# A change to a kernel

A Trainium2 kernel in raw Bass. Each change is traced through the code before it is run; then its result is given, and at the end why.

## The inputs

From the reference program:

~~~python
kernel_name = 'mk_xattn_ffn_d2_seqx_r8_188b6d'
~~~

The reference program's inputs, by name, type and shape:

~~~text
x: float32 [4, 256, 256]
itok_BxS_13_99985: int32 [4, 256]
ctx_2048: float32 [4, 256, 256]
L0_ffn_Wq: float32 [256, 256]
L0_ffn_Wk: float32 [256, 256]
L0_ffn_Wv: float32 [256, 256]
L0_ffn_Wo: float32 [256, 256]
L0_ffn_w_ln1: float32 [256]
L0_ffn_w_ln2: float32 [256]
L0_ffn_Wr: float32 [8, 256]
L0_ffn_Wg: float32 [8, 512, 256]
L0_ffn_Wu: float32 [8, 512, 256]
L0_ffn_Wd: float32 [8, 256, 512]
L1_xattn_w: float32 [256]
L1_xattn_u: float32 [256]
L1_ffn_w1: float32 [1024, 256]
L1_ffn_w2: float32 [256, 1024]
~~~

## The kernel

This version passes the check below. Parts that the changes do not touch are left out, as marked.

~~~python
import concourse.bass as bass
from concourse import mybir
from contextlib import ExitStack
def mixed_block_kernel(nc, x, ids, ctx_t, wqkv_t, wo_t, wr_t, wexp, ln1, ln2, decay, decay_row, bonus, w1_t, w2_t, out):
    F = mybir.dt.float32
    R = mybir.dt.float32r
    BF = mybir.dt.bfloat16
    I32 = mybir.dt.int32
    U32 = mybir.dt.uint32
    ALU = mybir.AluOpType
    ACT = mybir.ActivationFunctionType
    AX = mybir.AxisListType.X
    P = 128
    D = 256
    KC = D // P
    N = x.shape[0]
    NT = N // P
    B = 4
    S = N // B
    TB = S // P
    NE_A = ctx_t.shape[1]
    H = 16
    HD = D // H
    NE = wexp.shape[0]
    INTER = 512
    IC = INTER // P
    WE = wexp.shape[2]
# ... lines 28 to 31 left out
    EPS = 1e-5
    MAGIC = 12582912.0
    BIG = 1e30
    ctx = ExitStack()
    with ctx:
        base = ctx.enter_context(ExitStack())
        def sb(scope, name, shape, dt=F):
            return scope.enter_context(nc.sbuf_tensor(name, shape, dt))
# ... lines 40 to 46 left out
        wo = sb(base, "wo", [P, KC, D])
        wr = sb(base, "wr", [P, KC, NE])
        w1q = sb(base, "w1q", [P, KC, F1], BF)
        w2q = sb(base, "w2q", [P, FC, D], BF)
        ident = sb(base, "ident", [P, P])
# ... lines 52 to 73 left out
        neghalf = sb(base, "neghalf", [P, 1])
        stat6 = sb(base, "stat6", [P, 2, 6])
        mv = sb(base, "mv", [P, 5, NT, 2])
        rs = sb(base, "rs", [P, 5, NT])
        rs_tmp = sb(base, "rs_tmp", [P, 5, NT, 3])
        rs_qkv = sb(base, "rs_qkv", [P, NT])
        logit = sb(base, "logit", [P, NT, NE])
# ... lines 81 to 103 left out
        incl_i = sb(base, "incl_i", [P, NE], I32)
        slot_tok = sb(base, "slot_tok", [P, NSE], I32)
        wabs = sb(base, "wabs", [P, 2])
        wmean = sb(base, "wmean", [P, 2])
        wscale = sb(base, "wscale", [P, 2])
# ... lines 109 to 116 stand in the diff
        w2_raw = we_hi[:, WE + KC * F1:WE + KC * F1 + FC * D].bitcast(F)
        scope_a = ExitStack()
        ctx_hi = sb(scope_a, "ctx_hi", [P, KC, NE_A * D], R)
        ctx_lo = sb(scope_a, "ctx_lo", [P, KC, NE_A * D], R)
        a_h = sb(scope_a, "a_h", [P, 2, D])
        a_hi = sb(scope_a, "a_hi", [P, 2, KC, P], R)
        a_lo = sb(scope_a, "a_lo", [P, 2, KC, P], R)
        a_u = sb(scope_a, "a_u", [P, 2, D])
        a_sig = sb(scope_a, "a_sig", [P, 2, D])
        a_act = sb(scope_a, "a_act", [P, 2, D])
        a_acthi = sb(scope_a, "a_acthi", [P, 2, KC, P], R)
# ... lines 128 to 147 stand in the diff
        scope_q.close()
        scope_e = ExitStack()
        o_t = sb(scope_e, "o_t", [P, H // 4, S])
        h_tok = sb(scope_e, "h_tok", [P, 2, D])
        ho_t = sb(scope_e, "ho_t", [P, 2, KC, P])
        x2_n = sb(scope_e, "x2_n", [P, 2, D])
        x2_t = sb(scope_e, "x2_t", [P, 2, KC, P])
        scope_e.close()
        scope_b.close()
# ... lines 157 to 191 left out
        bank = [ctx.enter_context(nc.psum_tensor(f"bank{i}", [P, 512], F)) for i in range(8)]
        qk_dram = nc.dram_tensor("qk_dram", (B, 2, 2, D, S), F, kind="Internal").ap()
        xn_dram = nc.dram_tensor("xn_dram", (N, D), F, kind="Internal").ap()
# ... lines 195 to 200 left out
        in_expert = [sem(f"in_expert{i}") for i in range(RING)]
        split_done = sem("split_done")
# ... lines 203 to 206 left out
        stats_in = [sem(f"stats_in{i}") for i in range(5)]
        rstd_in = [sem(f"rstd_in{i}") for i in range(5)]
# ... lines 209 to 239 left out
        pack_in = [sem(f"pack_in{b}") for b in range(B)]
        pack_ones = sem("pack_ones")
        b_v = sem("b_v")
        b_vaug = sem("b_vaug")
        s_done = sem("s_done")
        max_done = sem("max_done")
        nm_tr = sem("nm_tr")
        nm_row = sem("nm_row")
        nm_in = [sem(f"nm_in{b}") for b in range(B)]
        st_done = sem("st_done")
        exp_done = sem("exp_done")
        mask_done = sem("mask_done")
        av_done = sem("av_done")
        o_copied = sem("o_copied")
        ep_ot = sem("ep_ot")
        ep_h = sem("ep_h")
        ep_ht = sem("ep_ht")
        ep_htc = sem("ep_htc")
        ep_wo = sem("ep_wo")
        ep_xn = sem("ep_xn")
        ep_xt = sem("ep_xt")
        ep_xtc = sem("ep_xtc")
        ep_lg = sem("ep_lg")
        ep_lgc = sem("ep_lgc")
        x12_in = sem("x12_in")
        xn_out = [sem(f"xn_out{i}") for i in range(2)]
# ... lines 266 to 307 left out
        d_gr = sem("d_gr")
        d_gtr = sem("d_gtr")
        d_gtc = sem("d_gtc")
        d_down = sem("d_down")
# ... lines 312 to 338 stand in the diff
        def values_of(b):
            return ctx_sb[:, :, b * S:(b + 1) * S]
        def keys_of(b):
            return bank[KEY_BANK[b]][:, :].rearrange("p (k t) -> p k t", k=KC)
        @block.sync
        def _(sp):
            xv = x.rearrange("(i p) d -> p i d", p=P)
            sp.dma_start(x_sb[:, 0:2, :], xv[:, 0:2, :]).then_inc(in_x[0], 16)
            sp.dma_start(ctx_sb[:, :, :], ctx_t.rearrange("(k p) e f -> p k (e f)", p=P)).then_inc(in_ctx, 16)
            sp.dma_start(ids_sb[:, :], ids).then_inc(in_small, 16)
            sp.dma_start(x_sb[:, 2:NT, :], xv[:, 2:NT, :]).then_inc(in_x[1], 16)
            for dst, src in ((ln1_sb, ln1), (ln2_row, ln2.to_broadcast([P, D])), (decay_sb, decay), (w_row, decay_row), (bonus_sb, bonus)):
                sp.dma_start(dst[:, :], src).then_inc(in_small, 16)
            sp.dma_start(wqkv[:, :, :], wqkv_t.rearrange("(k p) n -> p k n", p=P)).then_inc(in_attn_w, 16)
            sp.dma_start(wo[:, :, :], wo_t.rearrange("(k p) n -> p k n", p=P)).then_inc(in_attn_w, 16)
            sp.dma_start(wr[:, :, :], wr_t.rearrange("(k p) n -> p k n", p=P)).then_inc(in_attn_w, 16)
            sp.dma_start(w1_raw.rearrange("p (k n) -> p k n", k=KC), w1_t.rearrange("k p n -> p k n")).then_inc(in_ffn_w, 16)
            sp.dma_start(w2_raw.rearrange("p (k n) -> p k n", k=FC), w2_t.rearrange("k p n -> p k n")).then_inc(in_ffn_w, 16)
# ... lines 357 to 368 stand in the diff
                    for odd in range(2):
# ... lines 370 to 376 stand in the diff
                    sp.dma_start(qk_dram[b, qk].rearrange("l (k p) n -> p l k n", p=P),
                                 qk_parts[:, qk, :, :, :].bitcast(F)).then_inc(parts_out[b], 16)
            def store_max(b):
# ... lines 380 to 400 stand in the diff
                sp.wait_ge(m_y, done + 1)
                load_expert(e)
            for i in range(NT):
                sp.wait_ge(d_out, i + 1)
                sp.dma_start(out[i * P:(i + 1) * P, :], x_out[:, i % 2, :]).then_inc(out_done[i % 2], 16)
            for u in range(2):
                sp.wait_ge(out_done[u], 16 * (NT // 2))
        @block.gpsimd
        def _(pool):
            g = nc.gpsimd
            chain = [0]
            def link(ins):
                chain[0] += 1
                ins.then_inc(pool_chain, 1)
                pool.wait_ge(pool_chain, chain[0])
            def rsqrt(kind, i):
                pool.wait_ge(stats_in[kind], i + 1)
# ... lines 418 to 421 left out
            g.affine_select(out=ident[:, :], in_=ident[:, :], compare_op=ALU.not_equal, fill=1.0,
                            base=0, pattern=[[-1, P]], channel_multiplier=1).then_inc(consts, 1)
            for i in range(2):
                rsqrt(0, i).then_inc(rstd_in[0], 1)
# ... lines 426 to 432 left out
            for i in range(2, NT):
                rsqrt(0, i).then_inc(rstd_in[0], 1)
# ... lines 435 to 452 left out
            link(g.affine_select(out=causal[:, P:2 * P], in_=causal[:, P:2 * P], compare_op=ALU.is_ge,
                                 fill=-BIG, base=0, pattern=[[-1, P]], channel_multiplier=1))
            pool.sem_inc(consts, 1)
            g.memset(k_pack[0][:, :, :].bitcast(F), 1.0).then_inc(pack_ones, 1)
# ... lines 457 to 461 left out
            for i in range(NT):
                pool.wait_ge(a_y_in, i + 1)
                link(g.tensor_tensor(x_sb[:, i, :], x_sb[:, i, :], a_y[:, i % 2, 0, :], ALU.add))
                g.tensor_tensor(x_sb[:, i, :], x_sb[:, i, :], a_y[:, i % 2, 1, :], ALU.add).then_inc(a_x, 1)
                link(rsqrt(1, i))
                link(g.tensor_tensor(rs_tmp[:, 1, i, 1:2], rs[:, 1, i:i + 1], rs[:, 1, i:i + 1], ALU.mult))
                link(g.tensor_tensor(rs_tmp[:, 1, i, 1:2], rs_tmp[:, 1, i, 1:2], mv[:, 1, i, 1:2], ALU.mult))
                link(g.tensor_scalar(rs_tmp[:, 1, i, 1:2], rs_tmp[:, 1, i, 1:2], EPS, 1.0, ALU.add, ALU.mult))
                link(g.tensor_tensor(rs_tmp[:, 1, i, 2:3], rs_tmp[:, 1, i, 1:2], neghalf[:, :], ALU.pow))
                g.tensor_tensor(rs_qkv[:, i:i + 1], rs[:, 1, i:i + 1], rs_tmp[:, 1, i, 2:3], ALU.mult)\
# ... lines 472 to 478 stand in the diff
                r = e % RING
                hi = we_hi[:, r * WE:(r + 1) * WE]
                lo = we_lo[:, r * WE:(r + 1) * WE]
# ... lines 482 to 507 stand in the diff
            for s in range(NSLOT):
                if s >= 2:
                    pool.wait_ge(xg_in[s % 2], 16 * (s // 2))
                g.indirect_dma_start(xg[:, s, :], None, xn_dram,
                                     bass.IndirectOffsetOnAxis(slot_tok[:, s:s + 1], 0)).then_inc(xg_in[s % 2], 16)
            for e in range(RING, NE):
                split_expert(e)
            pool.wait_ge(stats_in[2], NT)
            for i in range(NT):
                g.tensor_tensor(x_sb[:, i, :], x_sb[:, i, :], res[:, i, :], ALU.add).then_inc(x12_in, 1)
# ... lines 518 to 520 left out
            def gather(i):
                if i >= YB:
                    pool.wait_ge(stats_in[3], i - YB + 1)
# ... lines 524 to 527 left out
            def c_times_v(b):
# ... lines 529 to 531 left out
                if b >= 2:
                    pool.wait_ge(c_ytr, TB * (b - 1))
                g.tensor_tensor(e_v[:, b % 2, :, :], e, values_of(b), ALU.mult).then_inc(c_ev, 1)
            def d_round(step):
                if step < NT:
                    pool.wait_ge(d_inv, step + 1)
                    g.tensor_scalar(q_h[:, step % 2, :], q_h[:, step % 2, :], q_inv[:, step, 0:1], MAGIC,
                                    ALU.mult, ALU.add).then_inc(d_hr, 1)
# ... lines 540 to 568 left out
        def _(act):
# ... lines 570 to 584 left out
            def a_shares2(i):
# ... lines 586 to 588 left out
                for e in range(2):
                    last = a.activation(a_y[:, i % 2, e, :], bank[2][:, e * D:(e + 1) * D], ACT.Copy,
                                        scale=emask[:, e, i:i + 1])
                last.then_inc(a_y01, 1)
            def b_turned(i):
                act.wait_ge(b_tr, i + 1)
                a.activation(h_t[:, :, i * P:(i + 1) * P], bank[6][:, 0:D].rearrange("p (k n) -> p k n", k=KC),
                             ACT.Copy).then_inc(b_ht, 1)
            def b_high(m):
# ... lines 598 to 601 left out
                a.activation(qk_parts[:, qk, 0, :, :], bank[7][:, :].rearrange("p (k n) -> p k n", k=KC),
                             ACT.Copy, scale=(HD ** -0.5 if qk == 0 else 1.0)).then_inc(b_hi, 1)
# ... lines 604 to 607 left out
            for i in range(NT + 4):
# ... lines 609 to 613 left out
                if i < NT:
# ... lines 615 to 617 left out
                    a.activation(a_acthi[:, i % 2, :, :].rearrange("p k n -> p (k n)"), bank[5][:, 0:D],
                                 ACT.Copy).then_inc(a_hi2_in, 1)
# ... lines 620 to 622 left out
                    a_first(i + 2)
                if i < NT:
                    a_shares2(i)
                if 2 <= i < NT + 2:
                    b_turned(i - 2)
# ... lines 628 to 674 stand in the diff
                act.wait_ge(m_tr, s + 1)
                if not first:
                    act.wait_ge(m_u, s - 1)
                a.activation(xg_hi[:, u, :, :].rearrange("p k n -> p (k n)"), bank[0][:, 0:D],
                             ACT.Copy).then_inc(m_xhi, 1)
# ... lines 680 to 682 left out
            def m_ahigh(s, u):
                act.wait_ge(m_at, s + 1)
                a.activation(act_hi[:, u, :, :].rearrange("p k n -> p (k n)"), bank[5][:, :],
                             ACT.Copy).then_inc(m_ahi, 1)
            def m_result(s, u, first=False):
# ... lines 688 to 690 left out
                a.activation(y_sb[:, u, :], bank[6 + u][:, 0:D], ACT.Copy).then_inc(m_yc, 1)
# ... lines 692 to 755 left out
            def d_gelu_of(i):
# ... lines 757 to 759 left out
                for c in range(2):
                    act.wait_ge(d_up, 2 * i + c + 1)
                    a.activation(q_g[:, i % 3, c * 512:(c + 1) * 512], bank[2 + c][:, :], ACT.Gelu,
                                 scale=q_deq[:, i, 0:1]).then_inc(d_gelu, 1)
# ... lines 764 to 778 left out
        def _(dve):
            v = nc.vector
            chain = [0]
            def link(ins):
                chain[0] += 1
                ins.then_inc(dve_chain, 1)
                dve.wait_ge(dve_chain, chain[0])
# ... lines 786 to 858 left out
            def b_norm(i):
                dve.wait_ge(rstd_in[1], i + 1)
# ... lines 861 to 864 left out
            def b_low(m):
                qk = m % 2
                dve.wait_ge(b_hi, m + 1)
                v.scalar_tensor_tensor(qk_parts[:, qk, 1, :, :], bank[7][:, :].rearrange("p (k n) -> p k n", k=KC),
                                       HD ** -0.5 if qk == 0 else 1.0, qk_parts[:, qk, 0, :, :].bitcast(F),
                                       ALU.mult, ALU.subtract).then_inc(b_lo, 1)
            def quantise(step):
                j = step // 3
                raw, dst = ((w1_raw, w1q), (w2_raw, w2q))[j]
                if step % 3 == 0:
                    link(v.tensor_scalar(raw, raw, wscale[:, j:j + 1], MAGIC, ALU.mult, ALU.add))
                elif step % 3 == 1:
                    link(v.tensor_scalar(raw, raw, MAGIC + 1.0, MAGIC - 1.0, ALU.min, ALU.max))
                else:
                    last = v.tensor_scalar(dst[:, :, :].rearrange("p k n -> p (k n)"), raw, MAGIC, None, ALU.subtract)
                    if j == 1:
                        last.then_inc(w_quant, 1)
            def row_max(m):
                b, h = where(m)
# ... lines 884 to 893 stand in the diff
            a_low(0)
            a_low(1)
            for i in range(2, 4):
                stats(0, i, x_sb[:, i, :])
# ... lines 898 to 900 left out
            for i in range(NT + 4):
# ... lines 902 to 923 left out
                if i == 1:
                    dve.wait_ge(in_ffn_w, 32)
                    v.tensor_reduce(wabs[:, 0:1], w1_raw, AX, ALU.add, apply_absolute_value=True)
                    v.tensor_reduce(wabs[:, 1:2], w2_raw, AX, ALU.add, apply_absolute_value=True).then_inc(w_abs_in, 1)
# ... lines 928 to 931 left out
            def ep_norm(i):
                t = i % TB
                dve.wait_ge(ep_ot, i + 1)
                o = ep_banks(i)[0][:, :].rearrange("p (h c) -> p h c", h=H)
                link(v.reciprocal(rden[:, t, :], o[:, :, HD]))
                if i >= 2:
                    dve.wait_ge(ep_ht, i - 1)
                v.tensor_tensor(h_tok[:, t, :].rearrange("p (h d) -> p h d", h=H), o[:, :, 0:HD],
                                rden[:, t, :].unsqueeze(2).to_broadcast([P, H, HD]), ALU.mult).then_inc(ep_h, 1)
            def ep_add(i):
                dve.wait_ge(ep_wo, i + 1)
                link(v.tensor_tensor(res[:, i, :], ep_banks(i)[1][:, D:2 * D], res[:, i, :], ALU.add))
                link(v.bn_stats(stat6[:, i % 2, :], res[:, i, :]))
                v.bn_aggr(mv[:, 2, i, :], stat6[:, i % 2, :]).then_inc(stats_in[2], 1)
            def ep_rms(i):
                dve.wait_ge(rstd_in[2], i + 1)
                if i >= 2:
                    dve.wait_ge(ep_xt, i - 1)
                    dve.wait_ge(xn_out[i % 2], 16 * (i // 2))
                v.scalar_tensor_tensor(x2_n[:, i % 2, :], res[:, i, :], rs[:, 2, i:i + 1], ln2_row[:, :],
# ... lines 952 to 988 stand in the diff
                last = v.tensor_copy(sel_f[:, c, :], top8i[:, :, c])
            link(last)
            for c in range(2):
                last = v.tensor_tensor(onehot[:, c, :, :], iota_e[:, :, :],
                                       sel_f[:, c, :].unsqueeze(2).to_broadcast([P, NT, NE]), ALU.is_equal)
            link(last)
            v.tensor_tensor(picked[:, 0:NT, :], onehot[:, 0, :, :], onehot[:, 1, :, :], ALU.add).then_inc(picked_in, 1)
# ... lines 996 to 1016 left out
            for c in range(2):
# ... lines 1018 to 1021 left out
                v.tensor_tensor(slot_val[:, c, :, :], slot_eq[:, c, :, :],
                                tok_no[:, :].unsqueeze(2).to_broadcast([P, NT, NSE]), ALU.mult).then_inc(route_oh, 1)
# ... lines 1024 to 1100 left out
            def c_result(i):
                dve.wait_ge(c_guess, i + 1)
                r, low = c_rec[:, i % 2, :], c_low[:, i % 2, :]
# ... lines 1104 to 1161 left out
        def _(pe):
            t_ = nc.tensor
# ... lines 1164 to 1167 left out
            def transpose_d(dst, src, chunks=KC, idt=None):
                for k in range(chunks):
                    last = t_.transpose(dst[:, k * P:(k + 1) * P], src[:, k * P:(k + 1) * P],
                                        ident[:, :] if idt is None else idt)
                return last
# ... lines 1173 to 1207 left out
            def b_product(n):
# ... lines 1209 to 1214 left out
                pe.wait_ge(b_ht, TB * (b + 1))
                for m in range(KC):
                    for k in range(KC):
                        last = t_.matmul(bank[7][:, m * S:(m + 1) * S],
                                         wqkv[:, k, qk * D + m * P:qk * D + (m + 1) * P],
                                         h_t[:, k, b * S:(b + 1) * S], start=(k == 0), stop=(k == KC - 1))
                last.then_inc(b_qk, 1)
            def score_rows(m):
                b, h = where(m)
                if h == 0:
                    pe.wait_ge(pack_in[b], 192)
# ... lines 1226 to 1233 stand in the diff
                last.then_inc(s_done, 1)
            a_first(0)
            a_first(1)
            for c in range(2):
                a_upper(0, c)
            for i in range(NT + 4):
# ... lines 1240 to 1253 left out
                if i == 2:
                    pe.wait_ge(w_abs_in, 1)
                    pe.wait_ge(consts, 2)
                    t_.matmul(bank[7][:, 0:2], ones_f[:, :], wabs[:, :], start=True, stop=True).then_inc(w_tot, 1)
# ... lines 1258 to 1264 left out
                for m in heads[2:]:
                    score_rows(m)
            def v_proj(b):
                for t in range(TB):
                    for k in range(KC):
                        last = t_.matmul(bank[1][:, t * D:(t + 1) * D], h_t[:, k, b * S + t * P:b * S + (t + 1) * P],
                                         wqkv[:, k, 2 * D:3 * D], start=(k == 0), stop=(k == KC - 1))
                last.then_inc(b_v, 1)
# ... lines 1273 to 1363 stand in the diff
            for i in range(NT):
                reps = NT - i
                last = t_.matmul(bank[1][:, (i + 1) * NE:(NT + 1) * NE].rearrange("p (i e) -> p i e", i=reps),
                                 ones_b[:, :], picked[:, i:i + 1, :].to_broadcast([P, reps, NE]),
# ... lines 1368 to 1444 left out
            def c_keys(i):
                b, tt = i // TB, i % TB
                dst = keys_of(b)
# ... lines 1448 to 1454 left out
            def c_result(i):
# ... lines 1456 to 1462 left out
                for j, (st, now) in enumerate(((q_st, e_now), (p_st, e_v))):
                    for k in range(KC):
                        dst = bank[i % 2][:, (1 - j) * D + k * P:(1 - j) * D + (k + 1) * P]
# ... lines 1466 to 1519 left out
def kernel(**inputs):
# ... lines 1521 to 1525 left out
    P, D = 128, 256
    x = arr("x")
    wg, wu, wd = arr("L0_ffn_Wg"), arr("L0_ffn_Wu"), arr("L0_ffn_Wd")
    NE, INTER = wg.shape[0], wg.shape[1]
# ... lines 1530 to 1560 left out
~~~

## The check

Each version is built for the chip and then run in the instruction-level simulator with its race detector on. The run must end, and the outputs must be finite and agree with the reference within bounds. A version can fail by a data race, a semaphore race, a deadlock, NaN or inf, wrong values, a read of memory that it has not written, or a refusal by the build. The simulator fills memory that was never written with NaN and refuses most reads of bytes that still belong to an earlier tile. The race detector takes semaphore waits and drains, with what follows from them, as order. Queue order serves between TensorE's matmuls and transposes, except in the row-tile case below; on another engine it does not order a compute instruction's write after an earlier compute instruction's read, whatever the distance. It also counts as data races, when nothing orders them, two engines on one PSUM bank and 32-partition quadrant, reads included; two matmuls from different row tiles of one tiling mode into one bank and quadrant; and two Pool instructions in which different Q7 cores both read or both write the same 16 partitions, the cores being counted from each operand's start partition. A wait on an engine's compute instruction covers its earlier compute instructions. Most reads of SBUF or PSUM bytes last written under another tensor's name are refused, padding included.

## Change 1, to the kernel above

~~~diff
--- before.py
+++ after.py
@@ -109,8 +109,14 @@
         YB = 4
         yc = sb(base, "yc", [P, YB, 2, D])
         hc = sb(base, "hc", [P, 2, D])
+        RING = 3
+        scope_p = ExitStack()
+        ring_hi = sb(scope_p, "ring_hi", [P, (RING - 1) * WE])
+        q_pack2 = sb(scope_p, "q_pack2", [P, H // 2, S], R)
+        ring_lo = sb(scope_p, "ring_lo", [P, RING * WE - H // 2 * S])
+        k_pack2 = sb(scope_p, "k_pack2", [P, H // 2, S], R)
+        scope_p.close()
         scope_w = ExitStack()
-        RING = 3
         we_hi = sb(scope_w, "we_hi", [P, RING * WE], R)
         we_lo = sb(scope_w, "we_lo", [P, RING * WE], R)
         w1_raw = we_hi[:, WE:WE + KC * F1].bitcast(F)
@@ -128,20 +134,23 @@
         a_actlo = sb(scope_a, "a_actlo", [P, 2, KC, P], R)
         a_y = sb(scope_a, "a_y", [P, 2, 2, D])
         scope_a.close()
-        CLEAR = 832
+        CLEAR = 832 - 4 * 3 * P
+        E_RING = 8
         scope_b = ExitStack()
         q_pack1 = sb(scope_b, "q_pack1", [P, H // 2, S], R)
         k_pack1 = sb(scope_b, "k_pack1", [P, H // 2, S], R)
-        E_sb = sb(scope_b, "E_sb", [P, 4, 3 * P])
+        E_sb = sb(scope_b, "E_sb", [P, E_RING, 3 * P])
         v_aug = sb(scope_b, "v_aug", [P, 2, TB, H, 2 * HD])
         junk = sb(scope_b, "junk", [P, 2, 3 * P], BF)
         negmax = sb(scope_b, "negmax", [P, 2, TB, H])
         negmax_t = sb(scope_b, "negmax_t", [H, S], R)
         rden = sb(scope_b, "rden", [P, 2, H])
-        clear = sb(scope_b, "clear", [P, CLEAR])
+        if CLEAR > 0:
+            clear = sb(scope_b, "clear", [P, CLEAR])
         q_pack0 = sb(scope_b, "q_pack0", [P, H // 2, S], R)
         k_pack0 = sb(scope_b, "k_pack0", [P, H // 2, S], R)
-        q_pack, k_pack = (q_pack0, q_pack1), (k_pack0, k_pack1)
+        q_pack = (q_pack0, q_pack1, q_pack2, q_pack0)
+        k_pack = (k_pack0, k_pack1, k_pack2, k_pack0)
         scope_q = ExitStack()
         qk_parts = sb(scope_q, "qk_parts", [P, 2, 2, KC, S], R)
         xn_b = sb(scope_q, "xn_b", [P, 2, D])
@@ -312,27 +321,38 @@
         d_out = sem("d_out")
         out_done = [sem(f"out_done{i}") for i in range(2)]
         block = ctx.enter_context(nc.Block())
-        NSTEP = B * H
-        S_FIRST, S_END = 3, 13
-        NM_STEP = 14
-        V_STEP = 11
+        NP = B * H // 2
+        HP = H // 2
+        ROWS = [[8, 9], [10], [11, 12], [13], [14, 15], [16], [17, 18], [19], [20, 21], [22], [23], [],
+                [24, 25], [26], [27, 28], [29], [30, 31]] + [[]] * (NP + HP - 17)
+        NM_AT = {6: 1, 11: 2, 18: 3}
         FIRST_HEADS = [0] * NT + [3, 6, 9, 12, H]
         W_PIECES = 4
-        AV_LAG = 3
-        EP_OT = [3, 5]
-        EP_HT = [6, 8]
-        EP_WO = [7, 9]
-        EP_XT = [11, 14]
-        EP_LG = [13, 15]
+        V_AT = 1
+        QUANT_AT = 2 * HP
+        SPLIT_AT = [2 * HP, 3 * HP]
+        EP_OT = [1, 2]
+        EP_HT = [2, 3]
+        EP_WO = [3, 4]
+        EP_RMS = [4, 5]
+        EP_XT = [5, 6]
+        EP_LG = [6, 7]
         def ep_banks(i):
             return (bank[2], bank[3]) if i == NT - 1 else (bank[0], bank[1])
-        def next_heads(h):
-            upto = [min(max(g - S_FIRST, 0) * H // (S_END - S_FIRST), H) for g in (h, h + 1)]
-            return range(*upto)
+        def x2_bank(i):
+            return ep_banks(i)[i % 2]
+        def row_banks(b):
+            return bank[0:2] if b == 0 else bank[2:4]
         def first_heads(i):
             return range(FIRST_HEADS[i], FIRST_HEADS[i + 1])
         def where(n):
             return n // H, n % H
+        def ep_tiles(m, at):
+            b, hp = m // HP, m % HP
+            return [(b - 1) * TB + t for t in range(TB) if b >= 1 and hp == at[t]]
+        def quad_at(m):
+            g = m // 2 - 1
+            return g if m % 2 == 0 and 0 <= g < NP // 2 else None
         KEY_BANK = [4, 5, 7, 3]
         EXP_BANK = [6, 2, 6, 2]
         G_LAG = 2
@@ -357,12 +377,12 @@
             def load_expert(e):
                 r = e % RING
                 sp.dma_start(we_lo[:, r * WE:(r + 1) * WE].bitcast(F), wexp[e]).then_inc(in_expert[r], 16)
-            for e in range(RING):
+            for e in range(RING - 1):
                 load_expert(e)
             def load_pack(b):
                 sp.wait_ge(parts_out[b], 32)
-                if b >= 2:
-                    sp.wait_ge(st_done, H * (b - 1))
+                if b == 3:
+                    sp.wait_ge(st_done, H)
                 else:
                     sp.wait_ge(pack_ones, b + 1)
                 for qk, pack, order in ((0, q_pack, (0, 1, 0)), (1, k_pack, (0, 0, 1))):
@@ -370,7 +390,7 @@
                         for c, part in enumerate(order):
                             r0 = 64 * odd + HD * c
                             src = qk_dram[b, qk, part].rearrange("(j o d) n -> o d j n", o=2, d=HD)[odd]
-                            sp.dma_start(pack[b % 2][r0:r0 + HD, :, :].bitcast(F), src).then_inc(pack_in[b], 16)
+                            sp.dma_start(pack[b][r0:r0 + HD, :, :].bitcast(F), src).then_inc(pack_in[b], 16)
             def store_parts(b):
                 for qk in range(2):
                     sp.wait_ge(b_lo, 2 * b + qk + 1)
@@ -380,21 +400,29 @@
                 sp.wait_ge(nm_row, b + 1)
                 for odd in range(2):
                     r0 = 64 * odd + 3 * HD
-                    sp.dma_start(q_pack[b % 2][r0:r0 + 1, :, :].bitcast(F), negmax_t[odd:H:2, :].bitcast(F)).then_inc(nm_in[b], 16)
+                    sp.dma_start(q_pack[b][r0:r0 + 1, :, :].bitcast(F), negmax_t[odd:H:2, :].bitcast(F)).then_inc(nm_in[b], 16)
+            def store_x2(i):
+                sp.wait_ge(ep_xn, i + 1)
+                sp.dma_start(xn_dram[i * P:(i + 1) * P, :], x2_n[:, i % 2, :]).then_inc(xn_out[i % 2], 16)
             store_parts(0)
             load_pack(0)
             for b in range(1, B):
                 store_parts(b)
             load_pack(1)
-            for b in range(B + 1):
-                if b < B:
-                    store_max(b)
-                if 1 <= b < B - 1:
-                    load_pack(b + 1)
-                for i in range((b - 1) * TB, b * TB):
-                    if i >= 0:
-                        sp.wait_ge(ep_xn, i + 1)
-                        sp.dma_start(xn_dram[i * P:(i + 1) * P, :], x2_n[:, i % 2, :]).then_inc(xn_out[i % 2], 16)
+            load_pack(2)
+            store_max(0)
+            store_max(1)
+            load_pack(3)
+            store_max(2)
+            for i in range(TB):
+                store_x2(i)
+            store_max(3)
+            for i in range(TB, 2 * TB):
+                store_x2(i)
+            sp.wait_ge(st_done, 3 * H)
+            load_expert(RING - 1)
+            for i in range(2 * TB, NT):
+                store_x2(i)
             sp.wait_ge(route_pos, 1)
             for e in range(RING, NE):
                 done = sp.value_load(incl_i[0:1, e - RING:e - RING + 1], min_val=0, max_val=NSLOT)
@@ -472,7 +500,8 @@
                     .then_inc(rstd_in[1], 1)
             pool.wait_ge(a_down, 2 * NT)
             pool.wait_ge(stats_in[1], NT)
-            g.memset(k_pack[1][:, :, :].bitcast(F), 1.0).then_inc(pack_ones, 1)
+            for i in range(1, 3):
+                g.memset(k_pack[i][:, :, :].bitcast(F), 1.0).then_inc(pack_ones, 1)
             for i in range(2):
                 g.memset(v_aug[:, i, :, :, :], 1.0).then_inc(pack_ones, 1)
             def split_expert(e):
@@ -482,26 +511,25 @@
                 pool.wait_ge(in_expert[r], 16 * (e // RING + 1))
                 link(g.tensor_scalar(hi, lo.bitcast(F), 1.0, 0.0, ALU.mult, ALU.add))
                 g.tensor_tensor(lo, lo.bitcast(F), hi.bitcast(F), ALU.subtract).then_inc(split_done, 1)
-            for n in range(NSTEP + H):
-                b, h = where(n)
-                if n < NSTEP:
-                    pool.wait_ge(exp_done, n + 1)
-                    diag = E_sb[:, n % 4, :]
-                    g.affine_select(out=diag[:, 0:P], in_=diag[:, 0:P], compare_op=ALU.is_ge, fill=0.0,
-                                    base=0, pattern=[[1, P]], channel_multiplier=-1)
-                    g.affine_select(out=diag[:, 2 * P:3 * P], in_=diag[:, 2 * P:3 * P], compare_op=ALU.is_ge,
-                                    fill=0.0, base=0, pattern=[[1, P]], channel_multiplier=-1)\
-                        .then_inc(mask_done, 1)
-                if b >= 1:
-                    for t in range(TB):
-                        if h == EP_WO[t] + 1:
-                            i = (b - 1) * TB + t
-                            pool.wait_ge(stats_in[2], i + 1)
-                            link(g.tensor_tensor(rs_tmp[:, 2, i, 1:2], mv[:, 2, i, 0:1], mv[:, 2, i, 0:1], ALU.mult))
-                            link(g.tensor_tensor(rs_tmp[:, 2, i, 1:2], rs_tmp[:, 2, i, 1:2], mv[:, 2, i, 1:2], ALU.add))
-                            link(g.tensor_scalar(rs_tmp[:, 2, i, 1:2], rs_tmp[:, 2, i, 1:2], EPS, 1.0, ALU.add, ALU.mult))
-                            g.tensor_tensor(rs[:, 2, i:i + 1], rs_tmp[:, 2, i, 1:2], neghalf[:, :], ALU.pow)\
-                                .then_inc(rstd_in[2], 1)
+            for m in range(NP + HP):
+                if m < NP:
+                    for n in (2 * m, 2 * m + 1):
+                        pool.wait_ge(exp_done, n + 1)
+                        diag = E_sb[:, n % E_RING, :]
+                        g.affine_select(out=diag[:, 0:P], in_=diag[:, 0:P], compare_op=ALU.is_ge, fill=0.0,
+                                        base=0, pattern=[[1, P]], channel_multiplier=-1)
+                        g.affine_select(out=diag[:, 2 * P:3 * P], in_=diag[:, 2 * P:3 * P], compare_op=ALU.is_ge,
+                                        fill=0.0, base=0, pattern=[[1, P]], channel_multiplier=-1)\
+                            .then_inc(mask_done, 1)
+                for i in ep_tiles(m, EP_WO):
+                    pool.wait_ge(stats_in[2], i + 1)
+                    link(g.tensor_tensor(rs_tmp[:, 2, i, 1:2], mv[:, 2, i, 0:1], mv[:, 2, i, 0:1], ALU.mult))
+                    link(g.tensor_tensor(rs_tmp[:, 2, i, 1:2], rs_tmp[:, 2, i, 1:2], mv[:, 2, i, 1:2], ALU.add))
+                    link(g.tensor_scalar(rs_tmp[:, 2, i, 1:2], rs_tmp[:, 2, i, 1:2], EPS, 1.0, ALU.add, ALU.mult))
+                    g.tensor_tensor(rs[:, 2, i:i + 1], rs_tmp[:, 2, i, 1:2], neghalf[:, :], ALU.pow)\
+                        .then_inc(rstd_in[2], 1)
+            pool.wait_ge(st_done, B * H)
+            split_expert(RING - 1)
             pool.wait_ge(route_tok, 1)
             for u in range(2):
                 pool.wait_ge(xn_out[u], 16 * (NT // 2))
@@ -628,47 +656,43 @@
             def v_copy(b):
                 act.wait_ge(b_v, b + 1)
                 if b < 2:
-                    act.wait_ge(pack_ones, 4)
+                    act.wait_ge(pack_ones, 5)
                 a.activation(v_aug[:, b % 2, :, :, 0:HD],
                              bank[1][:, :].rearrange("p (t h d) -> p t h d", t=TB, h=H), ACT.Copy).then_inc(b_vaug, 1)
             def nm_copy(b):
                 act.wait_ge(nm_tr, b + 1)
                 if b >= 1:
                     act.wait_ge(nm_in[b - 1], 32)
-                a.activation(negmax_t[:, :], bank[1][0:H, 0:S], ACT.Copy, scale=-1.0).then_inc(nm_row, 1)
+                a.activation(negmax_t[:, :], row_banks(b)[0][0:H, 0:S], ACT.Copy, scale=-1.0).then_inc(nm_row, 1)
             v_copy(0)
             nm_copy(0)
             act.wait_ge(parts_out[B - 1], 32)
-            for n in range(NSTEP + H):
-                b, h = where(n)
-                if n < NSTEP:
-                    act.wait_ge(st_done, n + 1)
-                    if n >= 4:
-                        act.wait_ge(av_done, n - 3)
-                    a.activation(E_sb[:, n % 4, :], bank[4 + n % 2][:, 0:3 * P], ACT.Exp).then_inc(exp_done, 1)
-                m = n - AV_LAG
-                if 0 <= m < NSTEP and m % 4 == 3:
-                    gidx = m // 4
-                    act.wait_ge(av_done, m + 1)
+            for m in range(NP + HP):
+                b, hp = m // HP, m % HP
+                if m < NP:
+                    for n in (2 * m, 2 * m + 1):
+                        act.wait_ge(st_done, n + 1)
+                        if n >= E_RING:
+                            act.wait_ge(av_done, n - E_RING + 1)
+                        a.activation(E_sb[:, n % E_RING, :], bank[4 + n % 2][:, 0:3 * P], ACT.Exp).then_inc(exp_done, 1)
+                if m in NM_AT:
+                    nm_copy(NM_AT[m])
+                gidx = quad_at(m)
+                if gidx is not None:
+                    act.wait_ge(av_done, 4 * (gidx + 1))
                     if gidx >= 4:
                         act.wait_ge(ep_ot, TB * (gidx // 4))
                     a.activation(o_t[:, gidx % 4, :], bank[6 + gidx % 2][:, 0:S], ACT.Copy).then_inc(o_copied, 1)
-                if n < NSTEP and b + 1 < B:
-                    if h == V_STEP:
-                        v_copy(b + 1)
-                    if h == NM_STEP:
-                        nm_copy(b + 1)
-                if b >= 1:
-                    for t in range(TB):
-                        i = (b - 1) * TB + t
-                        if h == EP_HT[t]:
-                            act.wait_ge(ep_ht, i + 1)
-                            a.activation(ho_t[:, t, :, :], ep_banks(i)[1][:, 0:D].rearrange("p (k n) -> p k n", k=KC),
-                                         ACT.Copy).then_inc(ep_htc, 1)
-                        if h == EP_XT[t]:
-                            act.wait_ge(ep_xt, i + 1)
-                            a.activation(x2_t[:, t, :, :], ep_banks(i)[0][:, 0:D].rearrange("p (k n) -> p k n", k=KC),
-                                         ACT.Copy).then_inc(ep_xtc, 1)
+                if hp == V_AT and b + 1 < B:
+                    v_copy(b + 1)
+                for i in ep_tiles(m, EP_HT):
+                    act.wait_ge(ep_ht, i + 1)
+                    a.activation(ho_t[:, i % TB, :, :], ep_banks(i)[1][:, 0:D].rearrange("p (k n) -> p k n", k=KC),
+                                 ACT.Copy).then_inc(ep_htc, 1)
+                for i in ep_tiles(m, EP_XT):
+                    act.wait_ge(ep_xt, i + 1)
+                    a.activation(x2_t[:, i % TB, :, :], x2_bank(i)[:, 0:D].rearrange("p (k n) -> p k n", k=KC),
+                                 ACT.Copy).then_inc(ep_xtc, 1)
             act.wait_ge(gate_d, 1)
             a.activation(gate[:, 1, :], gate[:, 0, :], ACT.Exp).then_inc(gate_e, 1)
             def m_xhigh(s, u, first=False):
@@ -884,10 +908,12 @@
                 dve.wait_ge(s_done, m + 1)
                 if h == 0 and b >= 2:
                     dve.wait_ge(nm_tr, b - 1)
+                if h == 0 and b >= 1:
+                    dve.wait_ge(nm_row, b)
                 for t in range(TB):
                     keys = (t + 1) * P
                     last = v.tensor_tensor_reduce(
-                        out=junk[:, m % 2, t * P:t * P + keys], in0=bank[(2 if b >= 1 else 0) + h % 2][:, t * P:t * P + keys],
+                        out=junk[:, m % 2, t * P:t * P + keys], in0=row_banks(b)[h % 2][:, t * P:t * P + keys],
                         in1=causal[:, 2 * P - keys:2 * P], scale=1.0, scalar=-3e38, op0=ALU.add, op1=ALU.max,
                         accum_out=negmax[:, b % 2, t, h:h + 1])
                 last.then_inc(max_done, 1)
@@ -952,37 +978,35 @@
                                        ALU.mult, ALU.mult).then_inc(ep_xn, 1)
             def ep_top(i):
                 dve.wait_ge(ep_lg, i + 1)
-                link(v.tensor_copy(logit[:, i, :], ep_banks(i)[0][:, D:D + NE]))
+                link(v.tensor_copy(logit[:, i, :], x2_bank(i)[:, D:D + NE]))
                 link(v.max(top8[:, i, :], logit[:, i, :]))
                 v.max_index(top8i[:, i, :], top8[:, i, :], logit[:, i, :]).then_inc(ep_lgc, 1)
-            for n in range(NSTEP + H):
-                b, h = where(n)
-                if n < 6:
-                    quantise(n)
-                if 1 <= b <= RING and h < W_PIECES:
-                    e = b - 1
-                    if h == 0:
-                        dve.wait_ge(in_expert[e], 16)
-                    piece = slice(e * WE + h * WE // W_PIECES, e * WE + (h + 1) * WE // W_PIECES)
-                    link(v.tensor_copy(we_hi[:, piece], we_lo[:, piece].bitcast(F)))
-                    low = v.tensor_tensor(we_lo[:, piece], we_lo[:, piece].bitcast(F), we_hi[:, piece].bitcast(F),
-                                          ALU.subtract)
-                    if h == W_PIECES - 1:
-                        low.then_inc(split_done, 1)
-                if b >= 1:
-                    for t in range(TB):
-                        i = (b - 1) * TB + t
-                        if h == EP_OT[t]:
-                            ep_norm(i)
-                        if h == EP_WO[t]:
-                            ep_add(i)
-                        if h == EP_WO[t] + 3:
-                            ep_rms(i)
-                        if h == EP_LG[t]:
-                            ep_top(i)
-                if n < NSTEP and b + 1 < B:
-                    for j in next_heads(h):
-                        row_max((b + 1) * H + j)
+            def split_piece(e, j):
+                if j == 0:
+                    dve.wait_ge(in_expert[e], 16)
+                piece = slice(e * WE + j * WE // W_PIECES, e * WE + (j + 1) * WE // W_PIECES)
+                link(v.tensor_copy(we_hi[:, piece], we_lo[:, piece].bitcast(F)))
+                low = v.tensor_tensor(we_lo[:, piece], we_lo[:, piece].bitcast(F), we_hi[:, piece].bitcast(F),
+                                      ALU.subtract)
+                if j == W_PIECES - 1:
+                    low.then_inc(split_done, 1)
+            for m in range(NP + HP):
+                for r in ROWS[m]:
+                    for n in (2 * r, 2 * r + 1):
+                        row_max(n)
+                for i in ep_tiles(m, EP_OT):
+                    ep_norm(i)
+                for i in ep_tiles(m, EP_WO):
+                    ep_add(i)
+                for i in ep_tiles(m, EP_RMS):
+                    ep_rms(i)
+                for i in ep_tiles(m, EP_LG):
+                    ep_top(i)
+                if 0 <= m - QUANT_AT < 6:
+                    quantise(m - QUANT_AT)
+                for e, at in enumerate(SPLIT_AT):
+                    if 0 <= m - at < W_PIECES:
+                        split_piece(e, m - at)
             dve.wait_ge(ep_lgc, NT)
             v.tensor_tensor(gate[:, 0, :], top8[:, :, 1], top8[:, :, 0], ALU.subtract).then_inc(gate_d, 1)
             for c in range(2):
@@ -1226,8 +1250,8 @@
                 if m >= 2:
                     pe.wait_ge(max_done, m - 1)
                 r = slice(64 * (h % 2), 64 * (h % 2) + 3 * HD)
-                q, k = q_pack[b % 2], k_pack[b % 2]
-                dst = bank[(2 if b >= 1 else 0) + h % 2]
+                q, k = q_pack[b], k_pack[b]
+                dst = row_banks(b)[h % 2]
                 for t in range(TB):
                     last = t_.matmul(dst[:, t * P:t * P + (t + 1) * P], q[r, h // 2, t * P:(t + 1) * P],
                                      k[r, h // 2, 0:(t + 1) * P], start=True, stop=True)
@@ -1273,91 +1297,115 @@
             def max_rows(b):
                 pe.wait_ge(max_done, H * (b + 1))
                 for t in range(TB):
-                    last = t_.transpose(bank[1][0:H, t * P:(t + 1) * P], negmax[:, b % 2, t, :], ident[:, :])
+                    last = t_.transpose(row_banks(b)[0][0:H, t * P:(t + 1) * P], negmax[:, b % 2, t, :], ident[:, :])
                 last.then_inc(nm_tr, 1)
-            def score_cols(n):
-                b, h = where(n)
-                if h == 0:
+            def heads_of(r):
+                b, j = r // HP, r % HP
+                return b, j, [slice(64 * odd, 64 * odd + 3 * HD) for odd in range(2)]
+            def score_row_pair(r):
+                b, j, parts = heads_of(r)
+                if j == 0:
+                    pe.wait_ge(pack_in[b], 192)
+                    pe.wait_ge(nm_row, b)
+                pe.wait_ge(max_done, 2 * r)
+                q, k = q_pack[b], k_pack[b]
+                for t in range(TB):
+                    for odd in range(2):
+                        last = t_.matmul(bank[2 + odd][:, t * P:t * P + (t + 1) * P],
+                                         q[parts[odd], j, t * P:(t + 1) * P], k[parts[odd], j, 0:(t + 1) * P],
+                                         start=True, stop=True)
+                        if t == TB - 1:
+                            last.then_inc(s_done, 1)
+            def score_col_pair(r):
+                b, j, _ = heads_of(r)
+                if j == 0:
                     pe.wait_ge(nm_in[b], 32)
-                if n >= 2:
-                    pe.wait_ge(exp_done, n - 1)
-                r = slice(64 * (h % 2), 64 * (h % 2) + 3 * HD + 1)
-                q, k = q_pack[b % 2], k_pack[b % 2]
-                dst = bank[4 + n % 2]
-                t_.matmul(dst[:, 0:S], k[r, h // 2, 0:P], q[r, h // 2, :], start=True, stop=True)
-                t_.matmul(dst[:, S:S + P], k[r, h // 2, P:S], q[r, h // 2, P:S], start=True, stop=True)\
-                    .then_inc(st_done, 1)
-            def weighted_values(n):
-                b, h = where(n)
-                pe.wait_ge(mask_done, n + 1)
-                if h == 0:
+                if r >= 1:
+                    pe.wait_ge(exp_done, 2 * r)
+                q, k = q_pack[b], k_pack[b]
+                parts = [slice(64 * odd, 64 * odd + 3 * HD + 1) for odd in range(2)]
+                for odd in range(2):
+                    t_.matmul(bank[4 + odd][:, 0:S], k[parts[odd], j, 0:P], q[parts[odd], j, :], start=True, stop=True)
+                for odd in range(2):
+                    t_.matmul(bank[4 + odd][:, S:S + P], k[parts[odd], j, P:S], q[parts[odd], j, P:S],
+                              start=True, stop=True).then_inc(st_done, 1)
+            def weighted_values(g):
+                b = 4 * g // H
+                pe.wait_ge(mask_done, 4 * g + 4)
+                if g % 4 == 0:
                     pe.wait_ge(b_vaug, b + 1)
-                if n % 4 == 0 and n >= 8:
-                    pe.wait_ge(o_copied, n // 4 - 1)
-                r = slice(32 * (h % 4), 32 * (h % 4) + 32)
-                E = E_sb[:, n % 4, :]
-                dst = bank[6 + n // 4 % 2]
-                t_.matmul(dst[r, 0:S], v_aug[:, b % 2, 0, h, :], E[:, 0:S], start=True, stop=False)
-                t_.matmul(dst[r, P:S], v_aug[:, b % 2, 1, h, :], E[:, S:S + P], start=False, stop=True)\
-                    .then_inc(av_done, 1)
+                if g >= 2:
+                    pe.wait_ge(o_copied, g - 1)
+                dst = bank[6 + g % 2]
+                for half in range(TB):
+                    for n in range(4 * g, 4 * g + 4):
+                        h = n % H
+                        r = slice(32 * (n % 4), 32 * (n % 4) + 32)
+                        E = E_sb[:, n % E_RING, :]
+                        if half == 0:
+                            t_.matmul(dst[r, 0:S], v_aug[:, b % 2, 0, h, :], E[:, 0:S], start=True, stop=False)
+                        else:
+                            t_.matmul(dst[r, P:S], v_aug[:, b % 2, 1, h, :], E[:, S:S + P], start=False, stop=True)\
+                                .then_inc(av_done, 1)
             pe.wait_ge(b_lo, 2 * B)
             pe.wait_ge(max_done, H)
             v_proj(0)
+            max_rows(0)
             pe.wait_ge(b_vaug, 1)
-            max_rows(0)
-            for n in range(NSTEP + H):
-                b, h = where(n)
-                if n < NSTEP:
-                    score_cols(n)
-                if 0 <= n - AV_LAG < NSTEP:
-                    weighted_values(n - AV_LAG)
-                if b >= 1:
-                    for t in range(TB):
-                        i = (b - 1) * TB + t
-                        if h == EP_OT[t]:
-                            pe.wait_ge(o_copied, 4 * b)
-                            if 1 <= i < NT - 1:
-                                pe.wait_ge(ep_h, i)
-                            if 2 <= i < NT - 1:
-                                pe.wait_ge(ep_lgc, i if t == 0 else i - 1)
-                            for gr in range(H // 4):
-                                last = t_.transpose(ep_banks(i)[0][:, gr * P:(gr + 1) * P], o_t[:, gr, t * P:(t + 1) * P],
-                                                    ident[:, :])
-                            last.then_inc(ep_ot, 1)
-                        if h == EP_HT[t]:
-                            pe.wait_ge(ep_h, i + 1)
-                            if 1 <= i < NT - 1:
-                                pe.wait_ge(stats_in[2], i)
-                            pe.wait_ge(b_vaug, min(b + 1, B))
-                            pe.wait_ge(nm_row, min(b + 1, B))
-                            transpose_d(ep_banks(i)[1], h_tok[:, t, :]).then_inc(ep_ht, 1)
-                        if h == EP_WO[t]:
-                            pe.wait_ge(ep_htc, i + 1)
-                            for k in range(KC):
-                                last = t_.matmul(ep_banks(i)[1][:, D:2 * D], ho_t[:, t, k, :], wo[:, k, :],
-                                                 start=(k == 0), stop=(k == KC - 1))
-                            last.then_inc(ep_wo, 1)
-                        if h == EP_XT[t]:
-                            pe.wait_ge(ep_xn, i + 1)
-                            pe.wait_ge(ep_h, b * TB)
-                            if 1 <= i < NT - 1:
-                                pe.wait_ge(ep_lgc, i)
-                            transpose_d(ep_banks(i)[0], x2_n[:, i % 2, :]).then_inc(ep_xt, 1)
-                        if h == EP_LG[t]:
-                            pe.wait_ge(ep_xtc, i + 1)
-                            for k in range(KC):
-                                last = t_.matmul(ep_banks(i)[0][:, D:D + NE], x2_t[:, t, k, :], wr[:, k, :],
-                                                 start=(k == 0), stop=(k == KC - 1))
-                            last.then_inc(ep_lg, 1)
-                if n < NSTEP and b + 1 < B:
-                    for j in next_heads(h):
-                        score_rows((b + 1) * H + j)
-                    if h == V_STEP:
-                        pe.wait_ge(stats_in[2], TB * b)
-                        v_proj(b + 1)
-                    if h == NM_STEP:
-                        pe.wait_ge(b_vaug, b + 2)
-                        max_rows(b + 1)
+            for m in range(NP + HP):
+                b, hp = m // HP, m % HP
+                if m < NP:
+                    score_col_pair(m)
+                for r in ROWS[m]:
+                    score_row_pair(r)
+                if m in NM_AT:
+                    max_rows(NM_AT[m])
+                gidx = quad_at(m)
+                if gidx is not None:
+                    weighted_values(gidx)
+                if hp == V_AT and b + 1 < B:
+                    if b >= 1:
+                        pe.wait_ge(av_done, H * b)
+                        pe.wait_ge(ep_lgc, TB * (b - 1))
+                    v_proj(b + 1)
+                for i in ep_tiles(m, EP_OT):
+                    t = i % TB
+                    pe.wait_ge(o_copied, 4 * b)
+                    if 1 <= i < NT - 1:
+                        pe.wait_ge(ep_h, i)
+                    if 2 <= i < NT - 1:
+                        pe.wait_ge(ep_lgc, i if t == 0 else i - 1)
+                    for gr in range(H // 4):
+                        last = t_.transpose(ep_banks(i)[0][:, gr * P:(gr + 1) * P], o_t[:, gr, t * P:(t + 1) * P],
+                                            ident[:, :])
+                    last.then_inc(ep_ot, 1)
+                for i in ep_tiles(m, EP_WO):
+                    t = i % TB
+                    pe.wait_ge(ep_htc, i + 1)
+                    for k in range(KC):
+                        last = t_.matmul(ep_banks(i)[1][:, D:2 * D], ho_t[:, t, k, :], wo[:, k, :],
+                                         start=(k == 0), stop=(k == KC - 1))
+                    last.then_inc(ep_wo, 1)
+                for i in ep_tiles(m, EP_HT):
+                    t = i % TB
+                    pe.wait_ge(ep_h, i + 1)
+                    if 1 <= i < NT - 1:
+                        pe.wait_ge(stats_in[2], i)
+                    pe.wait_ge(b_vaug, min(b + 1, B))
+                    transpose_d(ep_banks(i)[1], h_tok[:, t, :]).then_inc(ep_ht, 1)
+                for i in ep_tiles(m, EP_LG):
+                    t = i % TB
+                    pe.wait_ge(ep_xtc, i + 1)
+                    for k in range(KC):
+                        last = t_.matmul(x2_bank(i)[:, D:D + NE], x2_t[:, t, k, :], wr[:, k, :],
+                                         start=(k == 0), stop=(k == KC - 1))
+                    last.then_inc(ep_lg, 1)
+                for i in ep_tiles(m, EP_XT):
+                    t = i % TB
+                    pe.wait_ge(ep_xn, i + 1)
+                    pe.wait_ge(ep_h, b * TB)
+                    pe.wait_ge(stats_in[2], i + 1)
+                    transpose_d(x2_bank(i), x2_n[:, i % 2, :]).then_inc(ep_xt, 1)
             pe.wait_ge(picked_in, 1)
             flat = picked[:, :, :].rearrange("p i e -> p (i e)")
             t_.matmul(bank[1][:, 0:(NT + 1) * NE], earlier[:, :], flat, start=True, stop=False)
~~~

### Trace

1. Hunks in order.
 - Allocation: new scope_p (ring_hi, q_pack2, ring_lo, k_pack2) laid over we_hi and we_lo; E_sb goes from 4 to 8 slots; CLEAR shrinks; q_pack and k_pack are now indexed by block 0..3.
 - Constants: steps are now head pairs m (NP + HP of them), with ROWS, NM_AT and the EP_* tables.
 - SP: only two experts are loaded early; load_pack(3) waits on st_done; stores are reordered; expert 2 is loaded after st_done reaches 3*H.
 - Pool: one more memset of ones; masks go by pair; expert 2 is split at the end.
 - ACT: exp by pair, nm_copy at NM_AT, quads of output.
 - DVE: row_max gains a nm_row wait; row_max, quantise and split_piece are placed by m.
 - PE: score_row_pair, score_col_pair and weighted_values by quad; max_rows targets row_banks(b)[0]; the epilogue order changes.

2. Sizes. `H = 16`, so `HP = H // 2` is 8. `B = 4` gives `NP = B * H // 2` = 32, and the loops run m = 0..39. One bank of 512 columns is viewed as `(k t)` with KC = 2 and t = S, so S = 256 and TB = 2. A pack tile holds 8*256 = 2048 words per partition.

3. CLEAR = 832 - 4*3*128 = 832 - 1536 = -704. The guard `if CLEAR > 0:` skips the tensor, and E_sb grows by 1536 words, so q_pack0 starts 704 words (2816 bytes) higher. Total SBUF use cannot be formed, because many allocations are left out; growth of 2816 bytes is small.

4. Semaphore pack_ones: k_pack0 gives 1, the loop `for i in range(1, 3)` gives 2 and 3, and v_aug gives 4 and 5. `act.wait_ge(pack_ones, 5)` matches. load_pack(1) waits for 2 and load_pack(2) for 3. load_pack(3) waits for st_done 16, the 16 column products of block 0, which covers the reads of q_pack0 and k_pack0 by those products. The row products of block 0 came earlier on the same TensorE queue. These counts agree.

5. E_sb reuse: the exp of head n waits `av_done, n - E_RING + 1`. For n = 8 that is 1, the first weighted value, issued in quad 0. quad_at(m) is m // 2 - 1 for even m, so quad 0 stands at m = 2, and ACT needs head 8 at m = 4. PE reaches weighted_values(0) at m = 2, after masks 0..3 (m = 0 and 1). That closes for the first trips, provided that PE gets there and on to later steps.

6. Does the PE's row schedule agree with NM_AT? ROWS by index: 0 [8,9], 1 [10], 2 [11,12], 3 [13], 4 [14,15], 5 [16], 6 [17,18], 7 [19], 8 [20,21], 9 [22], 10 [23], 11 [], 12 [24,25], up to 16 [30,31]. The literal has 17 entries, matching `- 17`. Block 1 is r = 8..15 (m = 0..4), block 2 is r = 16..23 (m = 5..10), and block 3 is r = 24..31 (m = 12..16).

7. score_row_pair begins a block with `pe.wait_ge(nm_row, b)`. nm_row is raised once per nm_copy, at its `.then_inc(nm_row, 1)`. store_max(b) confirms the count, since it waits `nm_row, b + 1` for block b. For r = 8, b = 1 and the wait needs 1. PE issued `max_rows(0)` before the loop and ACT ran `nm_copy(0)` before its loop, so nm_row becomes 1 and m = 0 passes.

8. For r = 16, r // HP = 2 and j = 0, so the wait is nm_row >= 2. It stands in PE's step m = 5, after score_col_pair(5). The second increment comes from nm_copy(1). `NM_AT = {6: 1, 11: 2, 18: 3}` puts it in ACT's step 6, where it first waits `nm_tr, b + 1`, that is nm_tr >= 2. The second nm_tr comes from PE's own max_rows(1), under `if m in NM_AT:` at m = 6.

9. Is there another route to nm_row = 2? The printed incrementer is nm_copy alone, called with 0 and then from NM_AT. Before PE's m = 6 only max_rows(0) has been issued. PE's queue is sequential past a wait: it cannot reach max_rows(1) at m = 6 while it stands at m = 5. The cycle is PE (m = 5) waits nm_row 2; ACT (m = 6) waits nm_tr 2; PE must be in m = 6 to give it. Semaphores only rise here, so timing does not help.

10. Could it stop earlier? At m = 0, score_col_pair(0) needs nm_in[0] at 32, from store_max(0). SP gets there after load_pack(1) and load_pack(2), which need parts_out and pack_ones, all from work outside this loop. pack_in[1] for r = 8 comes from load_pack(1). At m = 1 v_proj(1) (V_AT) has b = 0 and no new wait. At m = 2 and m = 4 quads 0 and 1 need masks 0..7, from pairs 0..3. So PE reaches m = 5. On DVE, row_max for head 32 needs s_done 33, so DVE stops as well, at its own m = 5.

11. Does the same pattern recur for block 3? r = 24 is at m = 12 and needs nm_row 3; max_rows(2) is at m = 11. That order is sound; only block 2's start precedes its producer.

12. A second place: w2_raw begins at WE + KC*F1 in we_hi. The Gelu writes 2*512 columns of q_g, which points to F1 = 1024 and so w2_raw at WE + 2048 to WE + 4096. q_pack2 begins at 2*WE. With two 512-wide projections and one back, WE would be 2*2*512 + 4*256 = 3072, so w2_raw would be [5120, 7168) and q_pack2 [6144, 8192). load_pack(2) would then overwrite 1024 words that `quantise` reads only at m = 19, a read of bytes last written under another name. WE and F1 are set off the printed lines, so this rests on inference. It is also met only at m = 19, beyond the stop.

13. Weighing: the wait at m = 5 is certain on every schedule and comes first. The overlap of q_pack2 with w2_raw would be a refused read if the run went further. The forecast is a deadlock: PE at score_row_pair(16) waiting for nm_row 2, ACT at nm_copy(1) waiting for nm_tr 2.

Verdict before the run: it deadlocks (chance of passing: 2 in 100).

### Result

The version deadlocked.

~~~text
DeadlockException: Deadlock detected!
simulate(): machine quiescent with 17 timeline(s) still parked — deadlock:
  core 0 I-1225: parked on SemWait { wait: SyncWait { sync_type: semaphore, id: 173, ant_name: Some("st_done"), wait_mode: sem_ge_imm, wait_value: Some(13), wait_reg: None }, receive_overhead_ns: 4 }
  core 0 I-130: parked on SemWait { wait: SyncWait { sync_type: semaphore, id: 168, ant_name: Some("nm_row"), wait_mode: sem_ge_imm, wait_value: Some(2), wait_reg: None }, receive_overhead_ns: 0 }
  core 0 I-2135: parked on SemWait { wait: SyncWait { sync_type: semaphore, id: 165, ant_name: Some("s_done"), wait_mode: sem_ge_imm, wait_value: Some(33), wait_reg: None }, receive_overhead_ns: 11 }
  core 0 I-3472: parked on SemWait { wait: SyncWait { sync_type: semaphore, id: 168, ant_name: Some("nm_row"), wait_mode: sem_ge_imm, wait_value: Some(2), wait_reg: None }, receive_overhead_ns: 12 }
  core 0 I-512: parked on SemWait { wait: SyncWait { sync_type: semaphore, id: 174, ant_name: Some("exp_done"), wait_mode: sem_ge_imm, wait_value: Some(13), wait_reg: None }, receive_overhead_ns: 35 }
[cut]
~~~

## Trying a fix

Steps 7 to 9 found it: both `nm_row` 2 waits lack max_rows(1). `s_done` 33 is DVE's head 32; `st_done` 13 and `exp_done` 13 are head 12, so ACT stops before nm_copy(1). The listing is cut. Step 12's overlap and an early `b_vaug` count are mended too.

~~~diff
--- before.py
+++ after.py
@@ -120,6 +120,6 @@
         we_hi = sb(scope_w, "we_hi", [P, RING * WE], R)
         we_lo = sb(scope_w, "we_lo", [P, RING * WE], R)
-        w1_raw = we_hi[:, WE:WE + KC * F1].bitcast(F)
-        w2_raw = we_hi[:, WE + KC * F1:WE + KC * F1 + FC * D].bitcast(F)
+        w1_raw = we_hi[:, 0:KC * F1].bitcast(F)
+        w2_raw = we_hi[:, KC * F1:KC * F1 + FC * D].bitcast(F)
         scope_a = ExitStack()
         ctx_hi = sb(scope_a, "ctx_hi", [P, KC, NE_A * D], R)
@@ -326,9 +326,9 @@
         ROWS = [[8, 9], [10], [11, 12], [13], [14, 15], [16], [17, 18], [19], [20, 21], [22], [23], [],
                 [24, 25], [26], [27, 28], [29], [30, 31]] + [[]] * (NP + HP - 17)
-        NM_AT = {6: 1, 11: 2, 18: 3}
+        NM_AT = {4: 1, 11: 2, 18: 3}
         FIRST_HEADS = [0] * NT + [3, 6, 9, 12, H]
         W_PIECES = 4
         V_AT = 1
-        QUANT_AT = 2 * HP
+        QUANT_AT = HP
         SPLIT_AT = [2 * HP, 3 * HP]
         EP_OT = [1, 2]
@@ -1392,5 +1392,5 @@
                     if 1 <= i < NT - 1:
                         pe.wait_ge(stats_in[2], i)
-                    pe.wait_ge(b_vaug, min(b + 1, B))
+                    pe.wait_ge(b_vaug, min(b + 2, B))
                     transpose_d(ep_banks(i)[1], h_tok[:, t, :]).then_inc(ep_ht, 1)
                 for i in ep_tiles(m, EP_LG):
~~~

Rows 14 and 15 end block 1 at m = 4, so max_rows(1) and nm_copy(1) now precede row 16. The raw weights likely span words 0 to 4095, clear of q_pack2 at 6144, and `quantise` ends at m = 13, before slot 0 is split at 16. EP_HT now waits for v_copy(b + 1), which v_proj at V_AT had put ahead of it in bank 1. Left-out users of slot 0 are the main risk. Chance of passing: 75 in 100.

The patched version passed the check.

The run confirms the cure of the deadlock; the patched version was not run on a chip. The edits are not proven one by one: the `w1_raw`, `w2_raw` and `QUANT_AT` lines rest on inferred widths, and no run showed that overlap or the `b_vaug` hazard. The new `NM_AT` entry asks for `max_rows(1)` two steps earlier, `quantise` moves up a block, and EP_HT waits for one `v_copy` more in blocks 1 and 2.

## Why change 1 failed

The rule comes from the code: each engine runs its own stream in order, and nothing behind an unmet wait can raise the semaphore waited for.

Before the change, `score_rows` had no `nm_row` wait, and a block's `max_rows` at `NM_STEP` came before the row scores of the block after it.

A chip would hang too, since no instruction that can still run raises `nm_row`; the Trainium skill's page on debugging hangs lists unsatisfiable semaphore waits as a cause.

The trace in hindsight. The forecast of a deadlock was right. Steps 8 and 9 decided it.

Steps 9 and 13 misplace ACT. "ACT (m = 6) waits nm_tr 2" and "ACT at nm_copy(1) waiting for nm_tr 2" are false: it is parked at the exp of head 12, earlier in that step. The cycle holds either way. It also means that moving `max_rows(1)` ahead of pair 16 on PE alone would not have sufficed.

The trace missed bank 1. `v_proj(b + 1)` now stands before EP_HT, whose `b_vaug` wait of b + 1 did not count the `v_copy(b + 1)` that reads the bank. Before the change `V_STEP` came after both EP_HT steps, so that count was enough.

To carry over. When a loop's work is rescheduled by tables, follow each wait back through its producers on every engine involved: none of them may stand behind a wait that can be met only after the waiter has gone on. Check the earlier waits in each producer's own step as well, and recount each wait whose producer has moved ahead of it.
